# A change to a kernel

A Trainium2 kernel in raw Bass. Each change is traced through the code before it is run; then its result is given, and at the end why.

## The inputs

The reference program's inputs, by name, type and shape:

~~~text
x: float32 [2, 512, 128]
cond_1024: float32 [2, 128]
itok_BxSx2_0_63: int32 [2, 512, 2]
mask_BxS_bk0: bool [2, 512]
L0_cond_W_ada: float32 [128, 768]
L0_cond_b_ada: float32 [768]
L0_cond_Wq: float32 [128, 128]
L0_cond_bq: float32 [128]
L0_cond_Wk: float32 [128, 128]
L0_cond_bk: float32 [128]
L0_cond_Wv: float32 [128, 128]
L0_cond_bv: float32 [128]
L0_cond_Wo: float32 [128, 128]
L0_cond_bo: float32 [128]
L0_cond_W1: float32 [128, 512]
L0_cond_b1: float32 [512]
L0_cond_W2: float32 [512, 128]
L0_cond_b2: float32 [128]
L1_cond_qkv_w: float32 [128, 384]
L1_cond_qkv_b: float32 [384]
L1_cond_proj_w: float32 [128, 128]
L1_cond_proj_b: float32 [128]
L1_cond_fc1_w: float32 [128, 512]
L1_cond_fc1_b: float32 [512]
L1_cond_fc2_w: float32 [512, 128]
L1_cond_fc2_b: float32 [128]
L1_cond_ada_w: float32 [128, 768]
L1_cond_ada_b: float32 [768]
L2_cond_w_scale: float32 [128, 128]
L2_cond_w_offset: float32 [128, 128]
L2_cond_wq: float32 [128, 128]
L2_cond_wk: float32 [128, 128]
L2_cond_wv: float32 [128, 128]
L2_cond_wo: float32 [128, 128]
L2_cond_mlp_ln_scale: float32 [128]
L2_cond_w1: float32 [128, 512]
L2_cond_w2: float32 [512, 128]
L3_cond_ada_w: float32 [128, 384]
L3_cond_ada_b: float32 [384]
L3_cond_ssm_w1: float32 [128, 128]
L3_cond_ssm_b1: float32 [128]
L3_cond_ssm_w2: float32 [128, 128]
L3_cond_ssm_b2: float32 [128]
L3_cond_bwd_w1: float32 [128, 128]
L3_cond_bwd_b1: float32 [128]
L3_cond_bwd_w2: float32 [128, 128]
L3_cond_bwd_b2: float32 [128]
L3_cond_ffada_w: float32 [128, 384]
L3_cond_ffada_b: float32 [384]
L3_cond_ff_w1: float32 [128, 256]
L3_cond_ff_b1: float32 [256]
L3_cond_ff_w2: float32 [256, 128]
L3_cond_ff_b2: float32 [128]
~~~

## The kernel

This version passes the check below. Parts that the changes do not touch are left out, as marked.

~~~python
from contextlib import ExitStack
import numpy as np
import concourse.bass as bass
from concourse import mybir
F32 = mybir.dt.float32
BF16 = mybir.dt.bfloat16
I32 = mybir.dt.int32
U8 = mybir.dt.uint8
ALU = mybir.AluOpType
ACT = mybir.ActivationFunctionType
AX_X = mybir.AxisListType.X
P = 128
NB, S, D, H, HD, FF = 2, 512, 128, 16, 8, 512
T = S // P
LAYERS = 3
CHAINS = LAYERS * NB
LAST = CHAINS + NB - 1
SCORE_SCALE = [HD ** -0.5, HD ** -0.5, D ** -0.5]
EPS = [1e-5, 1e-6, 1e-5, 1e-6]
PARTS_Q = [0, 0, 0, 1, 1, 2]
PARTS_K = [0, 1, 2, 0, 1, 0]
STACK_K = 16 * len(PARTS_K)
HALVES = 2
PAIRS = H // HALVES
SPREAD = 8
MAX_COL, ZERO_COL = 6, 7
MAX_SLOTS = slice(SPREAD * 6 + MAX_COL, SPREAD * 9 + MAX_COL + 1, SPREAD)
ZERO_SLOTS = slice(SPREAD * 6 + ZERO_COL, SPREAD * 9 + ZERO_COL + 1, SPREAD)
MAX_BANKS = 3
EXP_BANKS = 4
RING_P = 16
MOD = 14
V_BIAS, V_ONE, V_BQ, V_BK, V_BV, V_B1, V_LN2, V_SSM1, V_FF1, V_TQ, V_TK, V_ZERO, V_N = 0, 14, [28, 31, 49], [29, 32, 49], [30, 33, 49], [34, 38, None], 42, 43, 45, [None, 47, 49], [None, 48, 49], 49, 50
W_Q, W_K, W_V, W_O, W_1, W_2, W_TQ, W_TK = 0, 128, 256, 384, 512, 1024, 1536, 1664
FIRST_PRODUCTS = [16, 2, 4, 14]
EARLY_GATES = 1
BESIDE_PRODUCTS = 3
HALF = S // 2
TH = T // 2
WHOLE = 2
QUARTERS = (3, 4)
GROUPS = H // 4
HALF_BEATS = PAIRS * TH
GROUP_BEATS = HALF_BEATS // GROUPS
QUADS = HALF_BEATS // 2
def cols_of(h):
    return slice(tiles_of(h)[0] * P, (tiles_of(h)[-1] + 1) * P)
def tiles_of(h):
    return range(T) if h == WHOLE else range(h - 1, h) if h in QUARTERS else range(h * TH, (h + 1) * TH)
def half_of(h):
    return 1 if h in QUARTERS else h
def pieces_of(k):
    return (0,) + QUARTERS if k == LAST else (0, 1)
def halves_of(h):
    return (0, 1) if h == WHOLE else (h,)
def chain_of_job_layers(k):
    return k // NB, k % NB
CHUNKS = {"W1": 4, "W1S": 2, "W1F": 2}
def max_pair_of(m):
    return 2 * (m // GROUP_BEATS) + (m % GROUP_BEATS) // TH, m % TH
def exp_pair_of(n):
    return 2 * (n // GROUP_BEATS) + n % 2, (n % GROUP_BEATS) // 2
JOBS = dict(zip("abcdefghijklq", [(k, h) for k in range(NB, CHAINS + NB) for h in pieces_of(k)]))
def with_counts(names, k, h):
    return [(name, k, h, names[:n].count(name)) for n, name in enumerate(names)]
def job_items(k, h):
    if k < NB:
        return with_counts(["ST", "XH", "TR", "K", "Q"], k, h)
    def mlp(w):
        return [w] * CHUNKS[w] + ["W2" + w[2:]]
    names = ["OT", "WO", "SX", "XH", "TR"] + mlp("W1") + ["SX", "XH", "TR"]
    if k < CHAINS:
        names += ["K", "Q", "RK", "RQ", "SQ"]
    else:
        names += ["MK"] + mlp("W1S") + ["SX", "XH", "TR"] + mlp("W1F")
    return with_counts(names, k, h)
def gelu_of(name, layer):
    return "GELU" if name == "W1S" or (name == "W1" and layer == 1) else "TANH"
def copies(k):
    return with_counts(["DK"] * 3 + ["DQ"] * 3, k, WHOLE)
def streams():
    half_jobs = range(2 * CHAINS)
    tiles = [("MAX", hc, m) for hc in half_jobs for m in range(HALF_BEATS)]
    table = {
        "E": [("EXP", hc, n, j) for hc in half_jobs for n in range(HALF_BEATS) for j in range(HALVES)],
        "m": [tile + (0,) for tile in tiles], "n": [tile + (1,) for tile in tiles],
        "S": [("SPLIT", G, 0, 0) for G in range(2 * CHAINS * GROUPS)], "R": [("ROWS", G, 0, 0) for G in range(2 * CHAINS * GROUPS)],
        "P": [("PV", i, 0, 0) for i in range(2 * CHAINS * QUADS)], "O": [("OUT", hc, 0, 0) for hc in half_jobs],
        "G": [("OG", hc, WHOLE, 0) for hc in half_jobs], "F": [("FOLD", k, WHOLE, 0) for k in range(NB, CHAINS + NB)],
        "V": [("V", k, WHOLE, 0) for k in range(1, CHAINS)], "Z": [("ZQ", k, WHOLE, 0) for k in range(NB, CHAINS)],
        "D": [item for k in range(1, CHAINS) for item in copies(k)],
        "t": with_counts(["ST", "XH", "TR", "K", "Q", "SQ"], 1, WHOLE),
        "A": [("ANG", b, WHOLE, 0) for b in range(NB)], "r": [("RED", n, WHOLE, 0) for n in range(2 * NB)], "s": [("SIN", 0, WHOLE, 0)],
        "x": [("XG0", 0, WHOLE, 0)], "y": [("GATE", 0, WHOLE, c) for c in range(EARLY_GATES, 3)],
    }
    return table | {letter: job_items(*job) for letter, job in JOBS.items()}
ORDER_TEXT = """
mnmnnmmnmSnmnRmntnmyASmEEnErEnmtnREEmytEEEnmPEmEnntSmmEEnRVEmDnEntEmnEmEDSPnmEEnEPRmmSEDEEnAnmtPRnDEmEnEPEmEmnEEmESPnEDmEnERDPnE
ErmnxPOEEmnEESPmEmEnRPmEEnGEEEmPESFEEnmnrPRmEanEEnEmESaEEPRanEmnEEPEmEmEEnPamEnEmEPnOErnEEaSGEmPRmnbamnabaabmbnEEabanEmEnbZbambb
SmnSabbsmnRbPPEnmnaaabEmaEnmEbESnmERPRmEEEnnbbbEEEmEnPDmmEnaEEPEnbEmEEDmSPEnEEmnRPDnOEmEDEEGmESPEnDcnDEEmRFccVnEmEPEcmnmESEcPnnE
mRccnmccnmESEcmnEEEmRPEnEEmnPEEEcmnEPmEncEEPSEnmnEEPmOEmcGRSEEnmcdEncddREEnmdEFmPPnEndmEcSddmncddnmEEdEZEdnmEEPmdEEnRPnEdcEmnESE
mddddREDnEmEdmESPDEnEmEnPRDmEnEDEmPEnEEDmnEEnPOESEDmEnmVGEmEnRSPenEmFEmPRnEmEEnPEmEnEEeEmEnSPmEnEmERPnEmEEEPenEEmePnEEmEnPOmSEnE
eGmERPEEnmfeeZnmfefSenmfeEnmEfRPennmfffefnEmEfefEEmnSEfneeePRmEefmEnEEnPmESEnffffREmEEemnESPmEEnmEPDRnnEEEmEPnEmEnEPmDODEfDDEDnE
EGSmEPEngmmEEEnRPSEEmnnEVgEmEEgEnPRmngEEPmnEEmEPESEmEnmEPRnEmEgnEEmPSEEnnEmPORnmgGggmnhgEmSEnhhggmEEEnEPgmEEnRPhgmnEmhggEnEEnmhh
nmhggShnEmESZhEhnmhERgPRnEEmPhEmEnEmhhnEhhEDDhESmEnEmPRnDEnEmEDPnmEEnEDDSPmEEnEmRPOEnmEEEGEnPimSEEEinmEEEPiRmEnEEnEPEmEEmEniSPEm
EnmEPRiEnEEmnPEmnEEEnPSmEnEmEPORmniGimniimEEnSiiRnEmEmEEVjnmEEnEiPEmEnEnEPESmnEiEmRiPmnjiSiFnEmEEnRPmnPEmEmEnjSEPEmEEEnPREmEnEmP
jnmOEEnEPmESEEGnEmEPREnkjmEnEmEPnEEESPREEkEkEPEEEEiEiEPkEEEFjPiPOkjjjGjqlkkjllqqlkjqkklqjlkqllklqqqjqqljljkqklijqlqkklllqjqljlqk
jqiijjlkqkiqljqqklqlkklk
"""
def make_order():
    first = with_counts(["ST", "XH", "TR", "K", "Q", "DK", "DK", "DK", "DQ", "DQ", "DQ", "V"], 0, WHOLE)
    first[5:5] = [("SQ", 0, h, 0) for h in range(2)]
    order = first[:2] + [("ADA0", 0, WHOLE, 0)] + first[2:]
    order += [("ADA1", 0, WHOLE, 0)] + [("GATE", 0, WHOLE, c) for c in range(EARLY_GATES)] + [("POS", 0, WHOLE, 0)]
    of = {letter: iter(stream) for letter, stream in streams().items()}
    order += [next(of[letter]) for letter in "".join(ORDER_TEXT.split())]
    assert all(next(stream, None) is None for stream in of.values())
    return order
EXP_ITEMS = ("EXP", "ROWS", "TR", "K", "Q", "V", "OT", "ANG", "W1", "W1S", "W1F")
MAX_ITEMS = ("MAX", "ADA0", "ADA1", "GATE", "OG", "WO", "RK", "RQ", "W2", "W2S", "W2F")
def shared(norm):
    return norm[1] in (0, 1) and norm[0] >= NB
def next_gated(k, c):
    layer = k // NB
    return {(1, 0): ("W2", k), (1, 1): ("WO", k + NB), (2, 0): ("W2", k), (3, 1): ("W2S", k), (3, 2): ("W2F", k)}.get((layer, c))
def exp_tile(hc, n, j):
    return 32 * hc + HALVES * n + j
ORDER = make_order()
def number_uses():
    exp_use, max_use, filled, e, m = {}, {}, [], 0, 0
    for item in ORDER:
        if item[0] in EXP_ITEMS:
            exp_use[item] = e
            e += 1
        elif item[0] in MAX_ITEMS:
            max_use[item] = m
            filled.append((m,))
            m += 1
    return exp_use, max_use, filled
EXP_USE, MAX_USE, FILLED = number_uses()
NEXT_IN_V_BANK = EXP_USE["V", 0, WHOLE, 0] + EXP_BANKS
def maxima_before(wanted):
    return [item for item in ORDER[:next(n for n, item in enumerate(ORDER) if wanted(item))] if item[0] == "MAX"]
ACCOMPANIED = maxima_before(lambda item: EXP_USE.get(item) == NEXT_IN_V_BANK)
BEFORE_EXP = maxima_before(lambda item: item[0] == "EXP")
FULL = {n: f + 1 for f, banks in enumerate(FILLED) for n in banks}
def previous_in_bank():
    before, latest = {}, {}
    for banks in FILLED:
        for n in banks:
            before[n] = latest.get(n % MAX_BANKS)
            latest[n % MAX_BANKS] = n
    return before
BEFORE = previous_in_bank()
def number_items(*names):
    numbers = {}
    for item in ORDER:
        if item[0] in names:
            numbers[item] = len(numbers)
    return numbers
NORM_NO = {item[1:]: n for item, n in number_items("ST", "SX").items()}
SCALED = {}
for _item in number_items("XH"):
    SCALED[_item[1:]] = max(SCALED.values(), default=0) + (1 if shared(_item[1:]) else len(tiles_of(_item[2])))
SHARED_NO = {norm: n for n, norm in enumerate(norm for norm in SCALED if shared(norm))}
COS_NO = {item: n for n, item in enumerate(i for i in number_items("K", "Q") if i[1] >= NB)}
ROPED_NO = number_items("RK", "RQ")
SPLIT_K_NO = {item[1:3]: n for n, item in enumerate(i for i in number_items("K", "RK") if i[0] == "RK" or i[1] < NB)}
SPLIT_Q_NO = {item[1:3]: n for n, item in enumerate(i for i in number_items("SQ") if i[1] > 0)}
FOLD_NO = {item[1]: n for item, n in number_items("FOLD").items()}
MASK_NO = {item[1:3]: n for item, n in number_items("MK").items()}
def norms_by_half():
    seen, slot, earlier = [[[] for t in range(T)] for _ in range(2)], {}, {}
    for k, h, c in NORM_NO:
        own = seen[k == LAST]
        slot[k, h, c] = 2 * (k == LAST) + len(own[tiles_of(h)[0]]) % 2
        earlier[k, h, c] = sorted({own[t][-2] for t in tiles_of(h) if len(own[t]) > 1})
        for t in tiles_of(h):
            own[t].append((k, h, c))
    return slot, earlier
SLOT, TWO_BEFORE = norms_by_half()
# ... lines 182 to 196 left out
GATED_NO = number_gated()
# ... lines 198 to 202 left out
    def two_later(norm):
        return [key for key in NORM_NO if norm in TWO_BEFORE[key]]
# ... lines 205 to 230 left out
GATE_OF = {("WO", 1): (0, 0), ("W2", 1): (0, 1), ("WO", 2): (1, 0), ("W2", 2): (1, 1), ("W2S", 3): (2, 0), ("W2F", 3): (2, 1)}
def build(nc, ins, y):
    ctx = ExitStack()
    with ctx:
        def sb(name, shape, dt=F32):
            return ctx.enter_context(nc.sbuf_tensor(name, shape, dt))
        def sem(name):
            return ctx.enter_context(nc.semaphore(name))
# ... lines 239 to 247 left out
        vec_qk = sb("vec_qk", [P, V_N])
# ... lines 249 to 268 left out
        work = sb("work", [P, 6, S])
        hid_12 = sb("hid", [P, 4, S])
        parts = sb("parts", [P, 2, 3, S], BF16)
# ... lines 272 to 286 left out
        def xhat(slot, t):
            return xhat_12[:, slot, t, :] if slot < 2 else work[:, slot - 2, t * P:(t + 1) * P]
        def hT(slot):
            return hT_12[:, slot, :] if slot < 2 else work[:, slot, :]
        def hid(k, c):
            return hid_12[:, c, :] if k < LAST else rot1[:, c // 2, c % 2, :]
        pflat = probs[:, :, :].rearrange("p a b -> p (a b)")
        first_ada, rows, cwide = pflat[:, 0:2 * D], w[1][:, 0:13 * D], xg[:, 0]
        def ada(col):
            if col < 2:
                return first_ada[:, col * D:(col + 1) * D]
            return w[2][:, (col - 2) * D:(col - 1) * D] if col < 16 else w[3][:, (col - 16) * D:(col - 15) * D]
        max_ps = ctx.enter_context(nc.psum_tensor("max_ps", [P, MAX_BANKS, S], F32))
        exp_ps = ctx.enter_context(nc.psum_tensor("exp_ps", [P, EXP_BANKS, S], F32))
        pv_ps = ctx.enter_context(nc.psum_tensor("pv_ps", [P, S], F32))
# ... lines 302 to 313 left out
        exp_full, exp_read = sem("exp_full"), sem("exp_read")
# ... lines 315 to 321 left out
        cos_done, roped, split_k, split_q = sem("cos_done"), sem("roped"), sem("split_k"), sem("split_q")
# ... lines 323 to 326 left out
        def max_bank(n):
            return max_ps[:, n % MAX_BANKS, :]
        def exp_bank(n):
            return exp_ps[:, n % EXP_BANKS, :]
        def read_by_act(use):
            return exp_read, EXP_USE[use] + 1
        def read_by_dve(use):
            return max_read, FULL[MAX_USE[use]]
        def mlp_weights(name, layer, b):
            if name in ("W1", "W2"):
                t = w[layer - 1]
                return t[:, W_1:W_1 + FF], t[:, W_2:W_2 + FF] if (name, layer) not in GATE_OF else wg[:, b, D:D + FF]
            t = w[LAYERS]
            return (t[:, 0:256], wg[:, b, D:D + 256]) if name in ("W1S", "W2S") else (t[:, 512:768], wg[:, b, D + 256:D + 512])
        def norm_of(name, k):
            layer = k // NB
            if layer == 0 or name == "W1":
                return 0
            return 2 if name == "W1F" else 1
        def h_of(name, k, h):
            return hT(SLOT[k, h if k < NB or h != WHOLE else 0, norm_of(name, k)])
        def h_ready(name, k, h):
            c = norm_of(name, k)
            return exp_read, max(EXP_USE["TR", k, hh, c] + 1 for hh in ((WHOLE,) if k < NB else halves_of(h)))
        def set_ones(engine, b):
            cols = v_ones[:, b].rearrange("p t (a c j) e -> p (t a) c j e", c=2, j=4)
            for c in range(2):
                ins = engine.memset(cols[:, :, c, :, 16 * c + HD:16 * c + HD + 1], 1.0)
            ins.then_inc(v_set[b], 1)
        LATE = 16 * 5
        W_IN = [48, 32, 32, 32]
        def q_rows_copied(k):
            return 16 * len(PARTS_Q) * (k // NB + 1) + 16 * (k // NB)
        block = ctx.enter_context(nc.Block())
        @block.sync
        def _(sp):
# ... lines 363 to 365 left out
            for j in range(HALVES):
                sp.dma_start(vec_qk[64 * j:64 * j + 64, :], ins["vec"][j::HALVES]).then_inc(small_in, 16)
            sp.dma_start(x[:, 1], ins["x"][1].rearrange("(t p) d -> p t d", p=P)).then_inc(x_in[1], 16)
            sp.dma_start(w[2][:, 0:14 * D], ins["ada"][:, 2 * D:16 * D]).then_inc(ada1_in, 16)
            sp.dma_start(w[3][:, 0:4 * D], ins["ada"][:, 16 * D:20 * D]).then_inc(ada1_in, 16)
            sp.dma_start(rows, ins["rows"].to_broadcast([P, 13 * D])).then_inc(rows_in, 16)
            def stack(k, which, part, target, of_part, split_done, split_no, done):
                b = k % NB
                sp.wait_ge(split_done, 3 * split_no[k, WHOLE if k < NB else 1] + part + 1)
                for r in range(len(of_part)):
                    if of_part[r] == part:
                        sp.dma_start(target[r::SPREAD, b], parts[:, which, part, :]).then_inc(done[b], 16)
            def load_weights(n, cols):
                sp.dma_start(w[n][:, cols], ins[f"w{n}"][:, cols]).then_inc(w_in[n], 16)
            def background(G):
                if G == 0:
                    sp.dma_start(mask_col_words[:, :], ins["mask_col"]).then_inc(late_in, 16)
                    for b in range(NB):
                        sp.dma_start(mask_words[:, b, :], ins["mask_row"][b:b + 1, :].to_broadcast([P, S // 4])).then_inc(late_in, 16)
                elif G == 2:
                    load_weights(0, slice(512, 1024))
# ... lines 387 to 396 left out
                    width = w[n].shape[1] // 2
                    load_weights(n, slice(width * (G % 2), width * (G % 2) + width))
            for item in ORDER:
                name, k, h, c = item
                if name == "ROWS":
                    G = k
                    hc, g = G // GROUPS, G % GROUPS
                    b = (hc // 2) % NB
                    sp.wait_ge(*read_by_act(item))
                    sp.dma_start(q_stack[MAX_SLOTS, b, 2 * g:2 * g + 2, cols_of(hc % 2)], mrows[:, G % 2, :]).then_inc(rows_in_stack[G % 2], 16)
                    background(G)
                if name == "ZQ":
                    sp.wait_ge(*read_by_act(("EXP", 2 * (k - NB) + 1, HALF_BEATS - 1, 1)))
                    sp.dma_start(q_stack[MAX_SLOTS, k % NB], k_stack[ZERO_SLOTS, k % NB]).then_inc(stacked_q[k % NB], 16)
                if name == "DK":
                    if k < NB and c == 0:
                        sp.wait_ge(k_zero[k], 1)
                        sp.wait_ge(ones_tile_set, 1)
                        sp.dma_start(k_stack[MAX_SLOTS, k], ones_rows[:, :].unsqueeze(1).to_broadcast([4, PAIRS, S])).then_inc(ones_set[k], 16)
                    stack(k, 0, c, k_stack, PARTS_K, split_k, SPLIT_K_NO, stacked_k)
                if name == "DQ":
                    if c == 0 and k == 1:
                        sp.wait_ge(q_zero[k], 1)
                    if k > 0:
                        stack(k, 1, c, q_stack, PARTS_Q, split_q, SPLIT_Q_NO, stacked_q)
                if name == "POS":
                    sp.dma_start(freq[:, :], ins["freq"]).then_inc(pos_in, 16)
                    sp.dma_start(pos_i[:, :, :], ins["pos"]).then_inc(pos_in, 16)
                    sp.wait_ge(q_zero[0], 1)
                    for r in range(len(PARTS_Q)):
                        sp.wait_ge(first_split[1], PARTS_Q[r] + 1)
                        sp.dma_start(q_stack[r::SPREAD, 0, :, HALF:S], parts[:, 1, PARTS_Q[r], HALF:S]).then_inc(stacked_q[0], 16)
                if name == "W2F":
                    b = k % NB
                    sp.wait_ge(*read_by_dve((name, k, h, 0)))
                    sp.dma_start(y[b, cols_of(h)].rearrange("(t p) d -> p t d", p=P), x[:, b, tiles_of(h)[0]:tiles_of(h)[-1] + 1]).then_inc(y_out, 16)
            sp.wait_ge(y_out, 16 * sum(len(pieces_of(CHAINS + b)) for b in range(NB)))
        @block.tensor
        def _(pe):
            def take_max(n):
                if BEFORE[n] is not None:
                    pe.wait_ge(max_read, FULL[BEFORE[n]])
            def take_exp(n):
                if n == NEXT_IN_V_BANK:
                    pe.wait_ge(beside_done, len(ACCOMPANIED) * BESIDE_PRODUCTS)
                if n >= EXP_BANKS:
                    pe.wait_ge(exp_read, n - EXP_BANKS + 1)
            def product_by_half(out, weights, rhs):
                for j in range(HALVES):
                    mm = pe.matmul(out[64 * j:64 * j + 64, :], weights[:, j::HALVES], rhs, start=True, stop=True)
                return mm
            def half(stack, b, pair, j):
                return stack[64 * j:64 * j + 64, b, pair, :]
            def first_products(n):
                for _ in range(n):
                    pe.matmul(pv_ps[:, :], warm[:, 0:P], warm[:, :], start=True, stop=True)
            def product_beside(j):
                pe.wait_ge(*read_by_act(("V", 0, WHOLE, 0)))
                out = exp_bank(EXP_USE["V", 0, WHOLE, 0]) if j == 1 else pv_ps[:, :]
                pe.matmul(out, half(k_stack, 0, 0, j)[:, 0:P], half(k_stack, 0, 0, j), start=True, stop=True).then_inc(beside_done, 1)
            def token_product(out, lhs, tiles, weights):
                for n, t in enumerate(tiles):
                    mm = pe.matmul(out[:, n * D:(n + 1) * D], lhs[:, t * P:(t + 1) * P], weights, start=True, stop=True)
                return mm
            def score_for_max(hc, m, j):
                n = MAX_USE["MAX", hc, m, j]
                pair, t = max_pair_of(m)
                t += TH * (hc % 2)
                b = (hc // 2) % NB
                take_max(n)
                return pe.matmul(max_bank(n), half(q_stack, b, pair, j)[:, t * P:(t + 1) * P], half(k_stack, b, pair, j), start=True, stop=True)
            def score_for_exp(hc, n, j, of_two):
                e = EXP_USE["EXP", hc, n, j]
                pair, k_tiles = exp_pair_of(n)
                b, kt = (hc // 2) % NB, TH * k_tiles + of_two
                if of_two == 0:
                    take_exp(e)
                return pe.matmul(exp_bank(e)[:, of_two * HALF:(of_two + 1) * HALF], half(k_stack, b, pair, j)[:, kt * P:(kt + 1) * P],
                                 half(q_stack, b, pair, j)[:, cols_of(hc % 2)], start=True, stop=True)
            def dense(item):
                name, k, h, c = item
                layer, b = chain_of_job_layers(k)
                cols, tiles = cols_of(h), tiles_of(h)
                if name == "ADA0":
                    n = MAX_USE[item]
                    pe.wait_ge(small_in, 80)
                    pe.wait_ge(ada0_in, 16)
                    take_max(n)
                    for m, col in enumerate((0, 1)):
                        mm = pe.matmul(max_bank(n)[:, 2 * m:2 * m + 2], ada(col), cond[:, :], start=True, stop=True)
                    mm.then_inc(max_full, 1)
# ... lines 488 to 510 left out
                elif name == "TR":
                    slot, n = SLOT[item[1:]], EXP_USE[item]
                    take_exp(n)
                    for j, t in enumerate(tiles):
                        if shared(item[1:]):
                            pe.wait_ge(*((xhat_ready, SCALED[item[1:]]) if j == 0 else (xhat_pool, SHARED_NO[item[1:]] + 1)))
                        else:
                            pe.wait_ge(xhat_ready, SCALED[item[1:]] - len(tiles) + j + 1)
                        mm = pe.transpose(exp_bank(n)[:, j * P:(j + 1) * P], xhat(slot, t), ident[:, :])
                    mm.then_inc(exp_full, 1)
                    if k == 0:
                        first_products(FIRST_PRODUCTS[2])
                elif name in ("K", "Q"):
                    n = EXP_USE[item]
                    o = W_K if name == "K" else W_Q
                    pe.wait_ge(*h_ready(name, k, h))
                    pe.wait_ge(w_in[layer], W_IN[layer] if layer else 16)
                    take_exp(n)
                    product_by_half(exp_bank(n)[:, 0:len(tiles) * P], w[layer][:, o:o + D], h_of(name, k, h)[:, cols]).then_inc(exp_full, 1)
                elif name == "V":
                    n = EXP_USE[item]
                    pe.wait_ge(*h_ready(name, k, h))
                    take_exp(n)
                    token_product(exp_bank(n), h_of(name, k, h), tiles, w[layer][:, W_V:W_V + D]).then_inc(exp_full, 1)
                elif name in ("RK", "RQ"):
                    n = MAX_USE[item]
# ... lines 537 to 541 left out
                elif name == "ANG":
                    n = EXP_USE[item]
                    pe.wait_ge(pos_ready, 1)
                    take_exp(n)
                    product_by_half(exp_bank(n), freq[:, :], pos_f[:, k, :]).then_inc(exp_full, 1)
                elif name == "OG":
                    n = MAX_USE[item]
                    pe.wait_ge(quad_out, k + 1)
                    take_max(n)
                    for t in range(TH):
                        for gg in range(2):
                            src, to = gg * HALF + t * P, (2 * t + gg) * P
                            mm = pe.transpose(max_bank(n)[:, to:to + P], oT_raw[:, src:src + P], ident[:, :])
                    mm.then_inc(max_full, 1)
                elif name == "OT":
                    n = EXP_USE[item]
                    pe.wait_ge(*read_by_dve(("OG", 2 * (k - NB) + half_of(h), WHOLE, 0)))
                    take_exp(n)
                    for tt, t in enumerate(tiles):
                        mm = pe.transpose(exp_bank(n)[:, tt * P:(tt + 1) * P], o_tok[:, half_of(h), t % TH, :], ident[:, :])
                    mm.then_inc(exp_full, 1)
                elif name == "WO":
                    n = MAX_USE[item]
# ... lines 565 to 570 left out
                elif name in CHUNKS:
# ... lines 572 to 581 left out
                    take_exp(n)
                    pe.matmul(exp_bank(n)[:, 0:len(tiles) * P], w1[:, c * P:(c + 1) * P], h_of(name, k, h)[:, cols], start=True, stop=True).then_inc(exp_full, 1)
                elif name[:2] == "W2":
                    n = MAX_USE[item]
# ... lines 586 to 599 left out
            for item in ORDER:
                name, k, h, c = item
                if name == "EXP":
                    hc, n, j = k, h, c
                    G = GROUPS * hc + n // GROUP_BEATS
                    if n % GROUP_BEATS == 0 and j == 0:
                        pe.wait_ge(rows_in_stack[G % 2], 16 * (G // 2 + 1))
                    score_for_exp(hc, n, j, 0)
                    score_for_exp(hc, n, j, 1).then_inc(exp_full, 1)
                elif name == "MAX":
                    hc, m, j = k, h, c
# ... lines 611 to 622 left out
                elif name == "ROWS":
                    G = k
# ... lines 625 to 628 left out
                    for t in range(TH):
                        mm = pe.transpose(out[0:8, t * P:(t + 1) * P], mparts[:, G % 2, t].rearrange("p a b -> p (a b)"), ident_bf[:, :])
                    mm.then_inc(exp_full, 1)
                elif name == "PV":
                    i = k
# ... lines 634 to 649 left out
        def _(act):
# ... lines 651 to 653 left out
            def zero(t, done):
                act.activation(t, half[:, 4:5].to_broadcast([P, t.shape[1]]), ACT.Copy).then_inc(done, 1)
            def first_query(h):
                n, own, bias = EXP_USE["Q", 0, WHOLE, 0], cols_of(h), vec_qk[:, V_BQ[0]:V_BQ[0] + 1]
                act.activation(parts[:, 1, 0, own], exp_bank(n)[:, own], ACT.Identity, bias=bias).then_inc(first_split[h], 1)
                act.activation(work[:, 1, own], exp_bank(n)[:, own], ACT.Identity, bias=bias).then_inc(first_half_read if h == 0 else exp_read, 1)
            def bring_table(f):
                act.activation(table_try[:, :], half[:, 4:5], f)
            def dense(item):
# ... lines 663 to 670 left out
                elif name == "DQ" and k == 0:
# ... lines 672 to 674 left out
                    for r in range(len(PARTS_Q)):
                        if PARTS_Q[r] == c:
                            act.dma_start(q_stack[r::SPREAD, b, :, 0:HALF], parts[:, 1, c, 0:HALF]).then_inc(first_q, 16)
                    if c == 2:
                        first_query(1)
                elif name == "TR":
                    slot, n = SLOT[item[1:]], EXP_USE[item]
                    if layer == 0:
                        act.wait_ge(mod_ready, 1)
                        sh, sc = modv[:, 0, b:b + 1], modv[:, 1, b:b + 1]
                    else:
# ... lines 686 to 689 left out
                        else:
                            sh, sc = modv[:, column, b:b + 1], modv[:, column + 1, b:b + 1]
                    act.wait_ge(exp_full, n + 1)
                    act.activation(hT(slot)[:, cols], exp_bank(n)[:, 0:width], ACT.Identity, bias=sh, scale=sc).then_inc(exp_read, 1)
                elif name in ("K", "Q"):
                    n = EXP_USE[item]
                    col = (V_BK if name == "K" else V_BQ)[layer]
                    if (name, k) == ("Q", 1):
                        for hh in range(2):
                            act.wait_ge(first_split[hh], 3)
                    elif k > 0:
                        act.wait_ge(split_k if name == "K" else split_q, 3 * (SPLIT_K_NO if name == "K" else SPLIT_Q_NO)[k - 1, WHOLE if k <= NB else h] + 3)
                    act.wait_ge(exp_full, n + 1)
                    if (name, k) == ("Q", 0):
                        first_query(0)
                    else:
                        act.activation(work[:, 0 if name == "K" else 1, cols], exp_bank(n)[:, 0:width], ACT.Identity, bias=vec_qk[:, col:col + 1]).then_inc(exp_read, 1)
                elif name == "OT":
                    n = EXP_USE[item]
                    col = V_BV[layer - 1]
                    act.wait_ge(exp_full, n + 1)
                    act.activation(oT[:, cols], exp_bank(n)[:, 0:width], ACT.Identity, bias=vec[:, col:col + 1]).then_inc(exp_read, 1)
                    if (k, h) == (LAST, QUARTERS[-1]):
                        bring_table(ACT.Gelu_apprx_tanh)
                elif name == "V":
                    n = EXP_USE[item]
                    if k < NB:
                        act.wait_ge(v_set[k], 2)
                    else:
                        act.wait_ge(quad_done, 2 * QUADS * (k - NB + 1))
                    act.wait_ge(exp_full, n + 1)
                    src = exp_bank(n).rearrange("p (u c j d) -> p u c j d", c=2, j=4, d=HD)
                    to = v_ones[:, b].rearrange("p t (a c j) e -> p (t a) c j e", c=2, j=4)
                    for cc in range(2):
                        last = act.activation(to[:, :, cc, :, 16 * cc:16 * cc + HD], src[:, :, cc], ACT.Copy)
                    last.then_inc(exp_read, 1)
                elif name in CHUNKS:
                    n = EXP_USE[item]
                    col = V_B1[layer - 1] if name == "W1" else V_SSM1 if name == "W1S" else V_FF1
                    f = ACT.Gelu if gelu_of(name, layer) == "GELU" else ACT.Gelu_apprx_tanh
                    bias = vec[:, V_ZERO:V_ZERO + 1] if col is None else vec[:, col + c:col + c + 1]
                    if (k, h, c) == (NB, 0, 0):
                        act.wait_ge(ang_ready, 4)
                    act.wait_ge(exp_full, n + 1)
                    act.activation(hid(k, c)[:, cols], exp_bank(n)[:, 0:width], f, bias=bias).then_inc(exp_read, 1)
                    if (k, h) == (LAST, QUARTERS[-1]) and name != "W1F" and c == CHUNKS[name] - 1:
                        bring_table(ACT.Gelu if name == "W1" else ACT.Gelu_apprx_tanh)
                elif name == "ANG":
                    n = EXP_USE[item]
                    act.wait_ge(exp_full, n + 1)
                    act.activation(ang[:, k, :], exp_bank(n), ACT.Copy).then_inc(exp_read, 1)
                elif name == "SIN":
                    act.wait_ge(ang_ready, 4)
                    act.activation(rot1[:, :, :, :], rot1[:, :, :, :], ACT.Sin).then_inc(sincos, 1)
            act.wait_ge(zeros_set, 1)
            bring_table(ACT.Exp)
            for item in ORDER:
                name, k, h, c = item
                if name == "EXP":
                    hc, n, j = k, h, c
                    e, tile = EXP_USE[item], exp_tile(hc, n, j)
                    act.wait_ge(exp_full, e + 1)
                    if tile == 0:
                        act.wait_ge(*read_by_dve(("ADA0", 0, WHOLE, 0)))
                    if tile >= RING_P:
                        act.wait_ge(quad_done, (tile - RING_P) // 4 + 1)
                    act.activation(probs[:, tile % RING_P, :], exp_bank(e), ACT.Exp, scale=SCORE_SCALE[hc // 2 // NB]).then_inc(exp_read, 1)
                elif name == "OUT":
                    hc = k
                    act.wait_ge(quad_done, QUADS * (hc + 1))
                    if hc > 0:
                        act.wait_ge(max_full, FULL[MAX_USE[("OG", hc - 1, WHOLE, 0)]])
                    act.activation(oT_raw[:, :], pv_ps[:, :], ACT.Copy).then_inc(quad_out, 1)
                elif name == "ROWS":
                    G, n = k, EXP_USE[item]
                    act.wait_ge(exp_full, n + 1)
                    if G >= 2:
                        act.wait_ge(rows_in_stack[G % 2], 16 * (G // 2))
                    act.activation(mrows[:, G % 2, :], exp_bank(n)[0:8].bitcast(BF16)[:, 0:HALF], ACT.Copy).then_inc(exp_read, 1)
                else:
                    dense(item)
        @block.vector
        def _(dve):
            steps = [0]
            def settle(ins):
                steps[0] += 1
                ins.then_inc(dve_step, 1)
                dve.wait_ge(dve_step, steps[0])
            def statistics(b, norm):
                slot, tiles = SLOT[norm], tiles_of(norm[1])
                for t in tiles:
                    ins = dve.bn_stats(bst[:, b, t, :], x[:, b, t, :])
                settle(ins)
                for t in tiles:
                    ins = dve.bn_aggr(mv[:, slot, t, :], bst[:, b, t, :])
                ins.then_inc(stats_ready, 1)
            def split_first_k():
                src, res = work[:, 0], work[:, 4]
                dve.wait_ge(*read_by_act(("K", 0, WHOLE, 0)))
                dve.tensor_reduce(parts[:, 0, 0], src.unsqueeze(2), AX_X, ALU.max).then_inc(split_k, 1)
                dve.wait_ge(split_k, 1)
                settle(dve.tensor_tensor(res, src, parts[:, 0, 0], ALU.subtract))
                dve.tensor_reduce(parts[:, 0, 1], res.unsqueeze(2), AX_X, ALU.max).then_inc(split_k, 1)
                dve.wait_ge(split_k, 2)
                dve.tensor_tensor(parts[:, 0, 2], res, parts[:, 0, 1], ALU.subtract).then_inc(split_k, 1)
            def dense(item):
                name, k, h, c = item
                layer, b = chain_of_job_layers(k)
                cols, tiles = cols_of(h), tiles_of(h)
                own = slice(tiles[0], tiles[-1] + 1)
                if name == "K" and k == 0:
                    split_first_k()
                elif name == "ADA0":
                    n = MAX_USE[item]
                    dve.wait_ge(max_full, FULL[n])
                    dve.tensor_tensor(modv[:, 0:2, :], max_bank(n)[:, 0:4].rearrange("p (m b) -> p m b", b=NB),
                                      vec[:, V_BIAS:V_BIAS + 2].unsqueeze(2).to_broadcast([P, 2, NB]), ALU.add).then_inc(max_read, 1)
                    dve.wait_ge(max_read, FULL[n])
                    dve.tensor_tensor(modv[:, 0:2, :], modv[:, 0:2, :],
                                      vec[:, V_ONE:V_ONE + 2].unsqueeze(2).to_broadcast([P, 2, NB]), ALU.add).then_inc(mod_ready, 1)
                    dve.wait_ge(silu_exp, 1)
                    settle(dve.tensor_scalar(silu[:, 1, :], silu[:, 0, :], 1.0, None, ALU.add))
                    settle(dve.reciprocal(silu[:, 2, :], silu[:, 1, :]))
                    dve.tensor_tensor(silu[:, 3, :], silu[:, 2, :], cond[:, :], ALU.mult).then_inc(cond_ready, 1)
                    dve.tensor_copy(ident_bf[:, :], ident[:, :]).then_inc(cond_ready, 1)
                    dve.wait_ge(cond_ready, 2)
                    dve.tensor_copy(cwide[:, 0:2, :], cond[:, :].unsqueeze(2).to_broadcast([P, NB, P]))
                    dve.tensor_copy(cwide[:, 2:4, :], silu[:, 3, :].unsqueeze(2).to_broadcast([P, NB, P])).then_inc(cond_ready, 1)
                elif name == "ADA1":
                    n = MAX_USE[item]
                    dve.wait_ge(max_full, FULL[n])
                    dve.tensor_tensor(modv[:, 2:14, :], max_bank(n)[:, 0:24].rearrange("p (m b) -> p m b", b=NB),
                                      vec[:, V_BIAS + 2:V_BIAS + 14].unsqueeze(2).to_broadcast([P, 12, NB]), ALU.add).then_inc(max_read, 1)
                    dve.wait_ge(max_read, FULL[n])
                    dve.tensor_tensor(modv[:, 2:14, :], modv[:, 2:14, :],
                                      vec[:, V_ONE + 2:V_ONE + 14].unsqueeze(2).to_broadcast([P, 12, NB]), ALU.add).then_inc(mod_ready, 1)
                elif name == "GATE":
                    n = MAX_USE[item]
                    dve.wait_ge(rows_in, 16)
                    dve.wait_ge(max_full, FULL[n])
                    dve.tensor_tensor(gate[:, c], max_bank(n).rearrange("p (g b d) -> p g b d", g=2, b=NB),
                                      rows[:, 2 * c * D:2 * (c + 1) * D].rearrange("p (g d) -> p g d", g=2).unsqueeze(2).to_broadcast([P, 2, NB, D]),
                                      ALU.add).then_inc(max_read, 1)
                elif name == "ST":
                    dve.wait_ge(x_in[k], 16)
                    statistics(b, item[1:])
# ... lines 836 to 852 left out
                elif name in ("RK", "RQ"):
                    m, n = 0 if name == "RK" else 1, MAX_USE[item]
                    earlier = (SPLIT_K_NO if m == 0 else SPLIT_Q_NO)[k - 1, WHOLE if k <= NB else h]
                    dve.wait_ge(split_k if m == 0 else split_q, 3 * earlier + 3)
                    sin = rot1[:, b, 0, cols] if layer == 1 else rot2[:, 0, cols]
                    dve.wait_ge(max_full, FULL[n])
# ... lines 859 to 861 left out
                    col = (V_TK if name == "RK" else V_TQ)[layer]
                    dve.scalar_tensor_tensor(out=work[:, 4 + m, cols], in0=max_bank(n)[:, 0:HALF], scalar=vec_qk[:, col:col + 1], in1=sin,
                                             op0=ALU.add, op1=ALU.mult).then_inc(max_read, 1)
                elif name == "OG":
                    n = MAX_USE[item]
                    src = max_bank(n).rearrange("p (u j c e) -> p u j c e", u=T, j=4, c=2)
                    to = o_tok[:, k % 2].rearrange("p t (g c j d) -> p (t g) j c d", g=2, c=2, j=4)
                    dve.wait_ge(max_full, FULL[n])
                    settle(dve.reciprocal(rden[:, :, :, :], src[:, :, :, :, HD]))
                    for cc in range(2):
                        ins = dve.tensor_tensor(to[:, :, :, cc], src[:, :, :, cc, 0:HD],
                                                rden[:, :, :, cc].unsqueeze(3).to_broadcast([P, T, 4, HD]), ALU.mult)
                    ins.then_inc(max_read, 1)
                elif name == "WO" or name[:2] == "W2":
                    n = MAX_USE[item]
                    src = max_bank(n)[:, 0:len(tiles) * D].rearrange("p (t d) -> p t d", d=D)
                    gated = (name, layer) in GATE_OF
                    dve.wait_ge(max_full, FULL[n])
                    if gated:
                        dve.wait_ge(xg_ready, GATED_NO[name, k, h] + 1)
                    if name == "W2S":
                        dve.wait_ge(mask_set, 1)
                        for tt, t in enumerate(tiles):
                            ins = dve.scalar_tensor_tensor(out=x[:, b, t, :], in0=src[:, tt, :], scalar=mask_col[:, b, t:t + 1],
                                                           in1=xg[:, b, t, :], op0=ALU.mult, op1=ALU.add)
                    else:
                        ins = dve.tensor_tensor(x[:, b, own], src, (xg if gated else x)[:, b, own], ALU.add)
                    ins.then_inc(max_read, 1)
                    if name != "W2F":
# ... lines 891 to 898 left out
            for item in ORDER:
                name, k, h, c = item
                if name == "SPLIT":
                    G = k
# ... lines 903 to 905 left out
                    if G >= 2:
                        dve.wait_ge(*read_by_act(("ROWS", G - 2, 0, 0)))
                    settle(dve.tensor_reduce(pt[:, :, 1:3, :], m.unsqueeze(4), AX_X, ALU.max))
                    dve.tensor_tensor(pt[:, :, 0::3, :], m, pt[:, :, 1:3, :], ALU.subtract).then_inc(max_split, 1)
                elif name == "MAX":
# ... lines 911 to 921 left out
        def _(pool):
            steps = [0]
            def settle(ins):
                steps[0] += 1
                ins.then_inc(pool_step, 1)
                pool.wait_ge(pool_step, steps[0])
            def inv_std(norm, eps):
                slot, tiles = SLOT[norm], tiles_of(norm[1])
                own = slice(tiles[0], tiles[-1] + 1)
                pool.wait_ge(stats_ready, NORM_NO[norm] + 1)
                settle(pool.tensor_scalar(var_eps[:, slot, own], mv[:, slot, own, 1], eps, 1.0, ALU.add, ALU.mult))
                pool.tensor_tensor(rstd[:, slot, own], var_eps[:, slot, own], half[:, own], ALU.pow).then_inc(rstd_ready, 1)
            def add_bias(step, k, h):
# ... lines 935 to 939 left out
                if step == "W2S":
# ... lines 941 to 943 left out
                    settle(ins)
                    pool.tensor_tensor(xg[:, b, own], xg[:, b, own], x[:, b, own], ALU.add).then_inc(xg_ready, 1)
                else:
                    pool.tensor_tensor(xg[:, b, own], x[:, b, own], gb.unsqueeze(1).to_broadcast([P, len(tiles), D]), ALU.add).then_inc(xg_ready, 1)
            def fold(out, weights, r, gi, b, chunks):
                return pool.tensor_tensor(out.rearrange("p (j d) -> p j d", j=chunks), weights.rearrange("p (j d) -> p j d", j=chunks),
                                          gate[:, r, gi, b, :].unsqueeze(1).to_broadcast([P, chunks, D]), ALU.mult)
            def split(which, no, cols, done):
                src, res, part = work[:, which, cols], work[:, 4 + which, cols], parts[:, which, :, cols]
                pool.tensor_scalar(part[:, 0], src, 1.0, 1.0, ALU.mult, ALU.mult).then_inc(done, 1)
                pool.wait_ge(done, 3 * no + 1)
                settle(pool.tensor_tensor(res, src, part[:, 0], ALU.subtract))
                pool.tensor_scalar(part[:, 1], res, 1.0, 1.0, ALU.mult, ALU.mult).then_inc(done, 1)
                pool.wait_ge(done, 3 * no + 2)
                pool.tensor_tensor(part[:, 2], res, part[:, 1], ALU.subtract).then_inc(done, 1)
            def add_turned(item):
                name, k, h, c = item
                m, cols = 0 if name == "RK" else 1, cols_of(h)
                pool.wait_ge(*read_by_dve(item))
                pool.wait_ge(cos_done, COS_NO[name[1], k, h, 0] + 1)
                pool.tensor_tensor(work[:, m, cols], work[:, 2 + m, cols], work[:, 4 + m, cols], ALU.add).then_inc(roped, 1)
                pool.wait_ge(roped, ROPED_NO[item] + 1)
            def dense(item):
# ... lines 967 to 969 left out
                if name == "RED":
# ... lines 971 to 982 left out
                    settle(pool.tensor_tensor(out, out, turns, ALU.add))
                    pool.tensor_scalar(out, out, pi, -pi, ALU.min, ALU.max).then_inc(ang_ready, 1)
                    pool.wait_ge(ang_ready, k + 1)
                elif name == "ST":
# ... lines 987 to 1032 left out
                elif name in ("K", "Q") and layer > 0:
# ... lines 1034 to 1038 left out
                    pool.wait_ge(*read_by_act(item))
                    pool.tensor_tensor(work[:, 2 + m, cols], work[:, m, cols], cos, ALU.mult).then_inc(cos_done, 1)
                elif name == "RK" or (name == "K" and k == 1):
                    if layer == 0:
# ... lines 1043 to 1050 left out
                elif name == "SQ" and k == 0:
# ... lines 1052 to 1054 left out
                    settle(pool.tensor_tensor(res, src, part[:, 0], ALU.subtract))
                    pool.tensor_scalar(part[:, 1], res, 1.0, 1.0, ALU.mult, ALU.mult).then_inc(first_split[h], 1)
                    pool.wait_ge(first_split[h], 2)
                    pool.tensor_tensor(part[:, 2], res, part[:, 1], ALU.subtract).then_inc(first_split[h], 1)
                    if h == 1:
                        pool.memset(q_stack[:, 1].rearrange("p h s -> p (h s)").bitcast(F32), 0.0).then_inc(q_zero[1], 1)
# ... lines 1061 to 1080 left out
    def vecs(*cols):
        return [np.asarray(c, f).reshape(-1, P) for c in cols]
    def heads_inner(m):
        return m.reshape(m.shape[:-1] + (H, HD)).swapaxes(-1, -2).reshape(m.shape)
    def layer(wq, wk, wv, wo, w1, w2):
        return np.concatenate([heads_inner(wq), heads_inner(wk), wv, wo, w1, rows_by_tile(w2)], 1)
    def turned(m, layer):
        return heads_inner(m)[..., [partner(d, layer) * H + h for d in range(HD) for h in range(H)]]
    def partner(d, layer):
        return (d + 2 if d % 4 < 2 else d - 2) if layer == 1 else (d + 1 if d % 2 == 0 else d - 1)
    def rows_by_tile(m):
        return m.reshape(-1, P, m.shape[1]).transpose(1, 0, 2).reshape(P, -1)
# ... lines 1093 to 1136 left out
def kernel(**inputs):
# ... lines 1138 to 1141 left out
    for name, a in lay_out({n: np.asarray(v) for n, v in inputs.items()}).items():
        a = np.ascontiguousarray(a)
        arrays[f"in_{name}_dram"] = a
        ins[name] = nc.dram_tensor(f"in_{name}_dram", a.shape, mybir.dt.from_np(a.dtype), kind="ExternalInput").ap()
    y = nc.dram_tensor("out_0_dram", (NB, S, D), F32, kind="ExternalOutput").ap()
# ... lines 1147 to 1150 left out
~~~

## The check

Each version is built for the chip and then run in the instruction-level simulator with its race detector on. The run must end, and the outputs must be finite and agree with the reference within bounds. A version can fail by a data race, a semaphore race, a deadlock, NaN or inf, wrong values, a read of memory that it has not written, or a refusal by the build. The simulator fills memory that was never written with NaN and refuses most reads of bytes that still belong to an earlier tile. The race detector takes semaphore waits and drains, with what follows from them, as order. Queue order serves between TensorE's matmuls and transposes, except in the row-tile case below; on another engine it does not order a compute instruction's write after an earlier compute instruction's read, whatever the distance. It also counts as data races, when nothing orders them, two engines on one PSUM bank and 32-partition quadrant, reads included; two matmuls from different row tiles of one tiling mode into one bank and quadrant; and two Pool instructions in which different Q7 cores both read or both write the same 16 partitions, the cores being counted from each operand's start partition. A wait on an engine's compute instruction covers its earlier compute instructions. Most reads of SBUF or PSUM bytes last written under another tensor's name are refused, padding included.

## Change 1, to the kernel above

~~~diff
--- before.py
+++ after.py
@@ -439,6 +439,8 @@
             def take_exp(n):
                 if n == NEXT_IN_V_BANK:
                     pe.wait_ge(beside_done, len(ACCOMPANIED) * BESIDE_PRODUCTS)
+                if n == EXP_USE["K", 0, WHOLE, 0] + EXP_BANKS:
+                    pe.wait_ge(split_k, 1)
                 if n >= EXP_BANKS:
                     pe.wait_ge(exp_read, n - EXP_BANKS + 1)
             def product_by_half(out, weights, rhs):
@@ -784,10 +786,11 @@
                     ins = dve.bn_aggr(mv[:, slot, t, :], bst[:, b, t, :])
                 ins.then_inc(stats_ready, 1)
             def split_first_k():
-                src, res = work[:, 0], work[:, 4]
+                src, res, n = work[:, 0], work[:, 4], EXP_USE["K", 0, WHOLE, 0]
+                dve.wait_ge(exp_full, n + 1)
+                dve.tensor_tensor(parts[:, 0, 0], exp_bank(n), vec_qk[:, V_BK[0]:V_BK[0] + 1].to_broadcast([P, S]), ALU.add).then_inc(split_k, 1)
+                dve.wait_ge(split_k, 1)
                 dve.wait_ge(*read_by_act(("K", 0, WHOLE, 0)))
-                dve.tensor_reduce(parts[:, 0, 0], src.unsqueeze(2), AX_X, ALU.max).then_inc(split_k, 1)
-                dve.wait_ge(split_k, 1)
                 settle(dve.tensor_tensor(res, src, parts[:, 0, 0], ALU.subtract))
                 dve.tensor_reduce(parts[:, 0, 1], res.unsqueeze(2), AX_X, ALU.max).then_inc(split_k, 1)
                 dve.wait_ge(split_k, 2)
~~~

### Trace

1. The diff, hunk by hunk.
- Hunk 1, `take_exp` on TensorE: adds `pe.wait_ge(split_k, 1)` when `n == EXP_USE["K", 0, WHOLE, 0] + EXP_BANKS`. Touches `split_k` and the reuse of the K bank of `exp_ps`.
- Hunk 2, `split_first_k` on VectorE: the first bf16 part `parts[:, 0, 0]` is now a `tensor_tensor` add of `exp_bank(n)` (PSUM) and a broadcast column of `vec_qk`, in place of the `tensor_reduce` of `work[:, 0]`. It waits on `exp_full >= n + 1`. The wait `read_by_act(("K", 0, WHOLE, 0))` moves below it and below `wait_ge(split_k, 1)`.

2. Numbers. `first` after the insertion at index 5 is ST, XH, TR, K, Q, SQ, SQ, DK×3, DQ×3, V, and `ADA0` goes in after XH. The members of `EXP_ITEMS` in order give TR(0) = 0, K(0) = 1, Q(0) = 2, V(0) = 3. So n = 1 and `exp_bank(1)` is `exp_ps[:, 1, :]`, 512 fp32, one whole bank. `NEXT_IN_V_BANK` = 3 + 4 = 7. The new condition fires at use 1 + 4 = 5, which is bank 5 % 4 = 1 again.

3. Who writes bank 1 before the new read? The TensorE K item: `product_by_half(exp_bank(n)[:, 0:len(tiles) * P], ...).then_inc(exp_full, 1)`. With h = WHOLE there are 4 tiles, so 512 columns, and partitions 0:64 and 64:128 for j = 0, 1. The increment sits on the last matmul. The Trainium skill (PSUM — Partial Sum Buffer) states that matmuls start and complete in program order. TR brought `exp_full` to 1 and K brings it to 2, which is the value in `dve.wait_ge(exp_full, n + 1)`. The read follows the write, and every byte read is written.

4. Are the new operands legal? There is one PSUM tensor input and one SBUF input, and the output is bf16 in SBUF of shape [128, 512]. `V_BK[0]` = 29, inside `V_N` = 50. `vec_qk` is loaded by two DMAs on `small_in`. TensorE waits `small_in >= 80` in ADA0, which precedes K in its stream, and VectorE waits on `max_full` in its own ADA0 and on `exp_full >= 2` here. Whether 80 is the full count depends on lines that are left out. The value written is bf16(psum + bias), the same quantity ScalarE puts in `work[:, 0]` before rounding, so the three-part split still sums to K.

5. Who else reads bank 1 at that time? ScalarE, in its K item with k = 0:
`act.wait_ge(exp_full, n + 1)`, then `act.activation(work[:, 0 ..., cols], exp_bank(n)[:, 0:width], ACT.Identity, bias=...).then_inc(exp_read, 1)`.
For ("K", 0) neither the `("Q", 1)` branch nor the `k > 0` branch is taken, so `exp_full >= 2` is its only printed wait. This read covers the K columns of bank 1 on all 128 partitions, that is all four quadrants.

6. Does anything order the ScalarE read and the new VectorE read?
- ScalarE before VectorE would need `exp_read >= 2` ahead of the `tensor_tensor`. That wait, `read_by_act(("K", 0, WHOLE, 0))` = (`exp_read`, 2), now stands two lines after it. VectorE's earlier items are ST, XH and ADA0. Their waits concern work that precedes TR(0), since ScalarE's TR needs `mod_ready` from VectorE's ADA0 and K follows TR.
- VectorE before ScalarE would need ScalarE to wait on `split_k >= 1`. Its `split_k` wait is under `elif k > 0`, so it is skipped. The head of ScalarE's `dense` (lines 663 to 670) is left out, but a wait there on `split_k >= 1` before K(0) would have deadlocked the passing version, where that increment followed `exp_read >= 2`.
Both engines are released by the same increment, `exp_full` reaching 2, and both read bank 1 on the same quadrants. The Trainium skill (PSUM — Partial Sum Buffer) says that two engines on one bank and quadrant collide even when both only read, ScalarE with VectorE included. The check counts exactly this pairing as a data race.

7. Reuse of bank 1. Use 5 waits on `split_k >= 1` (VectorE's read done) and `exp_read >= 5 - 4 + 1 = 2` (ScalarE's read done). The overwrite is therefore ordered after both readers, but hunk 1 does nothing for the readers against each other. It forms no cycle: `split_k` reaches 1 after `exp_full >= 2`, which TensorE issued four uses earlier.

8. Semaphore counts and the rest of the split. `split_k` still rises 1, 2, 3 from VectorE in this function, with `wait_ge(split_k, 1)` and `wait_ge(split_k, 2)` between them, so `stack` waits of 3·0 + part + 1 keep their meaning. `res = src - parts[:, 0, 0]` comes after `split_k >= 1` and `exp_read >= 2`, which cover both its inputs. The DK DMA of part 0 waits on `split_k >= 1`, the completion of the new write.

9. Weighing. Steps 3, 4, 7 and 8 find legal operands, written data, unchanged counts and no deadlock. Step 6 finds a VectorE read and a ScalarE read of `exp_ps` bank 1 with no semaphore path either way, on every schedule, at the first K product of the run. The race detector should report this as a PSUM bank conflict before anything else goes wrong.

Verdict before the run: it fails with a data race (chance of passing: 3 in 100).

### Result

The version failed with a data race.

~~~text
PsumBankConflict: PSUM bank conflict (core 0): Activation READ(exp_ps) and the earlier DVE READ(exp_ps) both use PSUM bank 4, partitions 0-31, and nothing orders them: the earlier instruction is DVE instruction #28 and engine Activation is only synchronized with DVE instructions through #21.
Prior Instruction I-6400 : DVE TensorTensor wait:S[exp_full]>=2 out=[dt.bfloat16@parts_set:[[3072, 128], [1, 512]]] in=[dt.float32@exp_ps_set+512:[[2048, 128], [1, 512]], dt.float32@vec_qk_set+29:[[50, 128], [0, 512]]] op=AluOpType.add  update:S[split_k]++1
Current Instruction I-4675 : ACT Activation wait:S[exp_full]>=2 out=[dt.float32@work_set:[[3072, 128], [1, 512]]] in=[dt.float32@exp_ps_set+512:[[2048, 128], [1, 512]], dt.float32@vec_qk_set+29:[[50, 128], [1, 1]], 1, 0] func=ActivationFunctionType.Identity  update:S[exp_read]++1
~~~

## Trying a fix

Step 6 already found this: both reads start at `exp_full>=2` with no path between them. The message's I-6400, DVE #28, is the new add; I-4675 is ScalarE's K activation. Bank 4 is `exp_ps` bank 1 after three `max_ps` banks. ScalarE must wait for `split_k`; VectorE waiting for `exp_read` would lose the early read.

~~~diff
--- before.py
+++ after.py
@@ -702,4 +702,6 @@
                     elif k > 0:
                         act.wait_ge(split_k if name == "K" else split_q, 3 * (SPLIT_K_NO if name == "K" else SPLIT_Q_NO)[k - 1, WHOLE if k <= NB else h] + 3)
+                    elif name == "K":
+                        act.wait_ge(split_k, 1)
                     act.wait_ge(exp_full, n + 1)
                     if (name, k) == ("Q", 0):
~~~

For the first K, ScalarE now reads the bank only after VectorE's add completes. Later `split_k` increments follow the counted one, so the wait is safe. The add needs nothing from ScalarE's K item. The remaining risk is a cycle: VectorE's `ADA0` waits for `silu_exp`, whose producer is left out. It likely stands before K in ScalarE's order, so a pass is probable. Chance of passing: 88 in 100.

The patched version passed the check.

The pass confirms that ordering ScalarE's read behind VectorE's add removes the conflict, and that no deadlock arises; the forecast's place for `silu_exp` was a guess at left-out lines. The patched version was not run on a chip. The patch cures the fault and keeps the early add, but gives up the overlap of the two reads. `pe.wait_ge(split_k, 1)` in `take_exp` now looks redundant, since `exp_read >= 2` implies it; no run tested its removal.

## Why change 1 failed

The deciding rule stands in the check and in the Trainium skill (PSUM — Partial Sum Buffer): two engines that access one bank and quadrant with nothing to order them conflict, read against read included. That page reports an error status and wrong read data on trn2 when such accesses overlap, so a chip is exposed too (not run). Before the change, VectorE took `work[:, 0]` from SBUF after `read_by_act(("K", 0, WHOLE, 0))`, so ScalarE alone read the bank in that use.

The trace in hindsight. Step 6 decided it, though one of its arguments reaches too far: `mod_ready` does not show that all of VectorE's `ADA0` waits concern work before TR(0), because `dve.wait_ge(silu_exp, 1)` comes after the `mod_ready` increment of `ADA0`. The verdict needed that point: had ScalarE raised `silu_exp` only after its K read, the wait would have ordered the add behind that read. The message, which reports that nothing orders the two reads, closes the gap. Step 4 left the `small_in` count open on left-out lines; the patched version still reads `vec_qk` in the add and passed, which bears out its load order and the values. Step 7's reuse of the bank passed too, with ScalarE's new wait in place.

To carry over. When a change moves an engine's read from an SBUF copy to the PSUM bank itself, list the other engines that read or write that bank and quadrant, whichever columns they touch, and look for a path of semaphore waits or drains that orders each of those accesses against the new read. A shared wait on the producer's semaphore orders each reader after the matmul, not one reader after the other.
